# A change to a kernel

A Trainium2 kernel in raw Bass. Each change is traced through the code before it is run; then its result is given, and at the end why.

## The inputs

From the reference program:

~~~python
kernel_name = 'mk_adj_preln_d1_adj_512_c73bf2'
_drawn_inputs = setup_inputs
def setup_inputs(seed: int = 0):
    np.random.seed(seed)
    _w = jnp.asarray
    def _rec_inputs():
        import jax
        import jax.numpy as jnp
        _gk = jax.random.key(seed)
        x = -0.0002928 + 1 * jax.random.normal(jax.random.fold_in(_gk, 1), (16, 1024, 512), jnp.float32)
        _w = (1.0 + jnp.arange(1024, dtype=jnp.float32)) ** -0.5
        _w = _w / _w.mean()
        _pij = jnp.clip(0.0078125 * _w[:, None] * _w[None, :], 0.0, 1.0)
        _a = jax.random.uniform(jax.random.fold_in(_gk, 2), (1024, 1024)) < _pij
        _a = jnp.logical_or(_a, jnp.eye(1024, dtype=bool))
        _af = _a.astype(jnp.float32)
        adj = _af
        return x, adj
    x, adj = _rec_inputs()
    def _L0_gnn_setup():
        import jax, jax.numpy as jnp
        import numpy as np
        B, N, D = (4, 2048, 512)
        H, HD = (8, 64)
        key = jax.random.key(seed)
        ks = jax.random.split(key, 6)
        x = jax.random.normal(ks[0], (B, N, D), dtype=jnp.float32)
        adj = (jax.random.uniform(ks[1], (N, N)) < 0.1).astype(jnp.float32)
        adj = jnp.maximum(adj, jnp.eye(N, dtype=jnp.float32))
        s = 0.02
        Wq = jax.random.normal(ks[2], (D, H * HD), dtype=jnp.float32) * s
        Wk = jax.random.normal(ks[3], (D, H * HD), dtype=jnp.float32) * s
        Wv = jax.random.normal(ks[4], (D, H * HD), dtype=jnp.float32) * s
        bq = jnp.zeros((H * HD,), dtype=jnp.float32)
        bk = jnp.zeros((H * HD,), dtype=jnp.float32)
        bv = jnp.zeros((H * HD,), dtype=jnp.float32)
        return {'x': x, 'adj': adj, 'Wq': Wq, 'bq': bq, 'Wk': Wk, 'bk': bk, 'Wv': Wv, 'bv': bv}
    _L0_gnn_all = _L0_gnn_setup()
    _L0_gnn_in = {k: v for k, v in _L0_gnn_all.items() if k in ('Wq', 'bq', 'Wk', 'bk', 'Wv', 'bv', )}
    del _L0_gnn_all
    return {
        "x": x,
        "adj": adj,
        "L0_gnn_Wq": _L0_gnn_in["Wq"],
        "L0_gnn_bq": _L0_gnn_in["bq"],
        "L0_gnn_Wk": _L0_gnn_in["Wk"],
        "L0_gnn_bk": _L0_gnn_in["bk"],
        "L0_gnn_Wv": _L0_gnn_in["Wv"],
        "L0_gnn_bv": _L0_gnn_in["bv"],
    }
def setup_inputs(seed=0):
    import zlib
    import numpy as np
    out = dict(_drawn_inputs(seed))
    spreads = {'L0_gnn_bq': (0.0, 0.8), 'L0_gnn_bk': (0.0, 0.8), 'L0_gnn_bv': (0.0, 0.1)}
    factors = {'L0_gnn_Wq': 7.476, 'L0_gnn_Wk': 6.99}
    for name, (base, spread) in spreads.items():
        noise = np.random.default_rng([zlib.crc32(name.encode()), seed]).standard_normal(out[name].shape)
        drawn = base * np.exp(spread * noise) if base else spread * noise
        out[name] = jnp.asarray(drawn.astype(out[name].dtype))
    for name, factor in factors.items():
        out[name] = (out[name] * factor).astype(out[name].dtype)
    return out
~~~

## The kernel

This version passes the check below. Parts that the changes do not touch are left out, as marked.

~~~python
from contextlib import ExitStack
import numpy as np
import concourse.bass as bass
from concourse import mybir
F32 = mybir.dt.float32
F32R = mybir.dt.float32r
BF16 = mybir.dt.bfloat16
ALU = mybir.AluOpType
ACT = mybir.ActivationFunctionType
AX = mybir.AxisListType
P = 128
B, N, D, H = 16, 1024, 512, 8
HD = D // H
C = D // P
NB = N // P
PAIRS = H // 2
GROUPS = 2 * H
GB = NB // 2
UNITS = GROUPS * NB
SBLOCKS = H * NB
SCALE = float(HD) ** -0.5
EPS = 1e-5
MASKED = 1.0e9
HALF = N // 2
RING = 8
LEAD = 5
LAG = 2
QK_SLOTS = ((4, 6), (8, 9), (12, 14), (16, 17))
QK_START = {32 * p + s: (p, k) for p in range(PAIRS) for k, (s, _) in enumerate(QK_SLOTS)}
QK_AT = {32 * p + s: (p, k) for p in range(PAIRS) for k, (_, s) in enumerate(QK_SLOTS)}
HT_SLOTS = (83, 84, 86, 88, 92, 94, 96, 103)
HT_AT = {s: t for t, s in enumerate(HT_SLOTS)}
STATS_AT = {s - 4: t for t, s in enumerate(HT_SLOTS)}
V_FROM = UNITS - 6
V_AT = {V_FROM + j: (1, j) for j in range(6)} | {0: (0, 6), 1: (0, 7)}
V_SPLIT_AT = {s + 1: v for s, v in V_AT.items() if s + 1 < UNITS} | {0: (0, 5)}
XLN = 3
XLN_USES = [len(range(r, NB, XLN)) for r in range(XLN)]
def some(n):
    return not (isinstance(n, int) and n <= 0)
def adj_preln_kernel(nc, x, adj, Wq, bq, Wk, bk, Wv, bv, out):
    with ExitStack() as ctx:
        def sb(name, shape, dt=F32):
            return ctx.enter_context(nc.sbuf_tensor(name, shape, dt))
        def sem(name):
            return ctx.enter_context(nc.semaphore(name))
        wqk_dram = nc.dram_tensor("wqk_split", [PAIRS, P, 2 * C * 2 * P], F32, kind="Internal").ap()
        probs = sb("probs", [P, RING, N])
        mask = sb("mask", [P, NB, N], BF16)
        hT = sb("hT", [P, 2, C, N], F32R)
        vs = sb("vs", [P, NB, H, 2 * HD], F32R)
# ... lines 52 to 57 left out
        wv = sb("wv", [P, 2, C, D], F32R)
        wqk = sb("wqk", [P, 2, C, 2, P], F32R)
        pT = sb("pT", [P, 2, 2, GB * P], F32R)
        oT = sb("oT", [P, GB * P])
        xres = sb("xres", [P, 2, NB, P])
        xln = sb("xln", [P, XLN, D])
        proj = sb("proj", [P, HALF])
        vb = sb("vb", [P, D])
        bv_all = sb("bv_all", [P, D])
        bqk = sb("bqk", [P, 2, PAIRS])
        ident = sb("ident", [P, P])
        yparts = sb("yparts", [P, GB, 2, HD])
        y = sb("y", [P, GB, HD])
        negmax = sb("negmax", [P, RING])
        rowsum = sb("rowsum", [P, 2 * RING])
        rinv = sb("rinv", [P, 2, GB])
        bn = sb("bn", [P, XLN, nc.vector.BN_STATS_DIM])
        mv = sb("mv", [P, XLN, 2])
        rstd = sb("rstd", [P, XLN])
        negmean = sb("negmean", [P, XLN])
        minus_half = sb("minus_half", [P, 1])
        stage = probs[:, 0:6, :].rearrange("p a n -> p (a n)").rearrange(
            "p (w c n) -> p w c n", w=3, c=C)
        wqk_stage = vs[:, :, :, :].rearrange("p a h d -> p (a h d)").rearrange(
            "p (r w c l n) -> p r w c l n", r=PAIRS, w=2, c=C, l=2)
        S = ctx.enter_context(nc.psum_tensor("S", [P, 2, N], F32))
        T = ctx.enter_context(nc.psum_tensor("T", [P, 2, GB * P], F32))
        O = ctx.enter_context(nc.psum_tensor("O", [P, GB * P], F32))
        misc = ctx.enter_context(nc.psum_tensor("misc", [P, D], F32))
        w_in, adj_in, b_in = sem("w_in"), sem("adj_in"), sem("b_in")
        wv_split, wqk_split, wqk_stored = sem("wv_split"), sem("wqk_split"), sem("wqk_stored")
        w_hi, w_used = sem("w_hi"), sem("w_used")
        mask_made, mask_zero, consts, ident_zero = sem("mask_made"), sem("mask_zero"), sem("consts"), sem("ident_zero")
        bias_made = sem("bias_made")
        wqk_in = sem("wqk_in")
        xln_in = [sem(f"xln_in{r}") for r in range(XLN)]
        xres_in = [sem(f"xres_in{r}") for r in range(2)]
        stored = [sem(f"stored{r}") for r in range(2)]
        bn_done, mv_done, ln_part, ln_done = sem("bn_done"), sem("mv_done"), sem("ln_part"), sem("ln_done")
        h_turned, h_hi, h_lo = sem("h_turned"), sem("h_hi"), sem("h_lo")
        qk_mm, qk_evac, qk_ready = sem("qk_mm"), sem("qk_evac"), sem("qk_ready")
        qk_high, k_own, k_natural = sem("qk_high"), sem("k_own"), sem("k_natural")
        v_mm, v_biased, v_hi, v_ready = sem("v_mm"), sem("v_biased"), sem("v_hi"), sem("v_ready")
# ... lines 101 to 103 left out
        o_copied, o_turned, y_summed, y_scaled, y_added = (
            sem("o_copied"), sem("o_turned"), sem("y_summed"), sem("y_scaled"), sem("y_added"))
        dve_passed, gp_passed, sp_passed = sem("dve_passed"), sem("gp_passed"), sem("sp_passed")
        block = ctx.enter_context(nc.Block())
        def qk_buffers(pair, second):
            if not second:
                return qA[:, :], k1A[:, :], k2A[:, :]
            r = pair % 2
            return qB[:, r, :], k1B[:, r, :], k2B[:, r, :]
        def before(b, slot, is_y, last):
            uses = []
            for s in range(slot + 1):
                if s in V_AT and not (last and s >= V_FROM):
# ... lines 117 to 120 left out
                    uses.append((s, False, qk_evac, 4 * (PAIRS * b + p + 1) + k + 1))
                if s in HT_AT and not last:
                    uses.append((s, False, h_lo, NB * (b + 1) + HT_AT[s] + 1))
                if s % NB == LAG:
                    uses.append((s, True, y_copied, GROUPS * b + s // NB))
            at = [n for n, use in enumerate(uses) if use[:2] == (slot, is_y)][0]
            if at == 0:
                return v_biased, NB * b + 6
            return uses[at - 1][2:]
        @block.sync
        def _(sp):
            def load_xln(b, t):
                sp.sem_inc(sp_passed)
                sp.dma_start(xln[:, t % XLN, :], x[b, t * P:(t + 1) * P, :]).then_inc(xln_in[t % XLN], 16)
            def load_xres(b, p):
                sp.sem_inc(sp_passed)
                src = x[b].rearrange("(i t) c -> t i c", t=P)[:, :, p * P:(p + 1) * P]
                sp.dma_start(xres[:, p % 2], src).then_inc(xres_in[p % 2], 16)
            def load_wqk(p):
                sp.dma_start(wqk[:].rearrange("p w c l n -> p (w c l n)").bitcast(F32),
                             wqk_dram[p]).then_inc(wqk_in, 16)
            def store(b, p):
                sp.sem_inc(sp_passed)
                dst = out[b].rearrange("(i t) c -> t i c", t=P)[:, :, p * P:(p + 1) * P]
                sp.dma_start(dst, xres[:, p % 2]).then_inc(stored[p % 2], 16)
            for t in range(XLN):
                sp.dma_start(xln[:, t, :], x[0, t * P:(t + 1) * P, :]).then_inc(xln_in[t], 16)
            for w, src in enumerate((Wq, Wk, Wv)):
                sp.dma_start(stage[:, w], src.rearrange("(c p) n -> p c n", p=P)).then_inc(w_in, 16)
            for w, src in enumerate((bq, bk)):
                sp.dma_start(bqk[:, w, :], src.rearrange("(r p) -> p r", p=P),
                             allow_slow_non_contiguous=True).then_inc(b_in, 16)
            sp.dma_start(bv_all[:], bv.partition_broadcast(P)).then_inc(b_in, 16)
            sp.wait_ge(wqk_split, 4)
            sp.dma_start(wqk_dram.rearrange("r p n -> p r n"),
                         wqk_stage.rearrange("p r w c l n -> p r (w c l n)").bitcast(F32)).then_inc(wqk_stored, 16)
            sp.wait_ge(w_used, 1)
            sp.dma_start(probs[:, :, :], adj.rearrange("(i p) n -> p i n", p=P)).then_inc(adj_in, 16)
            sp.wait_ge(wqk_stored, 16)
            load_wqk(0)
            for t in range(XLN, NB):
                sp.wait_ge(h_turned, t - XLN + 1)
                load_xln(0, t)
            for p in range(2):
                load_xres(0, p)
            sp.wait_ge(qk_mm, 4)
            load_wqk(1)
            def body(b, first=False, last=False):
                for p in range(PAIRS):
                    if not (first and p == 0):
# ... lines 171 to 184 left out
                        load_wqk((p + 2) % PAIRS)
                    if last:
                        continue
                    if p == 1:
                        sp.wait_ge(h_turned, NB * (b + 1))
                        for t in range(XLN):
                            load_xln(b + 1, t)
                    if p == 2:
# ... lines 193 to 204 left out
        def _(gp):
            gp.memset(ident[:], 0.0).then_inc(ident_zero, 1)
            gp.memset(minus_half[:], -0.5).then_inc(ident_zero, 1)
            gp.wait_ge(ident_zero, 2)
            gp.affine_select(out=ident[:], in_=ident[:], compare_op=ALU.not_equal, fill=1.0, base=0,
                             pattern=[[-1, P]], channel_multiplier=1).then_inc(consts, 1)
            def normalise(b, t):
                r, n = t % XLN, NB * b + t
                gp.wait_ge(mv_done, n + 1)
                gp.sem_inc(gp_passed)
                gp.tensor_scalar(rstd[:, r:r + 1], mv[:, r, 1:2], EPS, None, ALU.add).then_inc(ln_part, 1)
                gp.tensor_scalar(negmean[:, r:r + 1], mv[:, r, 0:1], -1.0, None, ALU.mult).then_inc(ln_part, 1)
                gp.wait_ge(ln_part, 3 * n + 2)
                gp.tensor_tensor(rstd[:, r:r + 1], rstd[:, r:r + 1], minus_half[:], ALU.pow).then_inc(ln_part, 1)
                gp.wait_ge(ln_part, 3 * n + 3)
                gp.sem_inc(gp_passed)
                gp.tensor_scalar(xln[:, r, :], xln[:, r, :], negmean[:, r:r + 1], rstd[:, r:r + 1],
                                 ALU.add, ALU.mult).then_inc(ln_done, 1)
            def split_v(b, j):
                gp.wait_ge(v_hi, NB * b + j + 1)
                v3 = vs[:, j, :, :].bitcast(F32)
                gp.tensor_tensor(vs[:, j, :, HD:], vb[:].rearrange("p (h d) -> p h d", h=H),
                                 v3[:, :, :HD], ALU.subtract).then_inc(v_ready, 1)
            def k_low(b, p, k):
# ... lines 229 to 231 left out
                for second in range(2):
                    _, k1, k2 = qk_buffers(p, second)
                    rows = slice(HD * second, HD * second + HD)
                    gp.tensor_tensor(k2[rows, cols], proj[rows, :], k1[rows, cols].bitcast(F32),
                                     ALU.subtract).then_inc(k_natural, 1)
                    gp.wait_ge(k_natural, n + 1 + second)
                gp.sem_inc(gp_passed)
            def finish(b, g):
                n, p = GROUPS * b + g, (g // 4) % 2
                if some(n):
                    gp.wait_ge(y_added, n)
                gp.wait_ge(y_copied, n + 1)
                gp.tensor_tensor(y[:], yparts[:, :, 0], yparts[:, :, 1], ALU.add).then_inc(y_summed, 1)
                gp.wait_ge(inverted, n + 1)
                gp.wait_ge(y_summed, n + 1)
                gp.tensor_tensor(y[:], y[:], rinv[:, g % 2, :].unsqueeze(2).to_broadcast([P, GB, HD]),
                                 ALU.mult).then_inc(y_scaled, 1)
                gp.wait_ge(y_scaled, n + 1)
                if g % 4 == 0:
                    gp.wait_ge(xres_in[p], 16 * (2 * b + (g // 8) + 1))
                cols = HD * ((g // 2) % 2)
                dst = xres[:, p, GB * (g % 2):GB * (g % 2) + GB, cols:cols + HD]
                gp.tensor_tensor(dst, dst, y[:], ALU.add).then_inc(y_added, 1)
            for t in range(NB):
                normalise(0, t)
            for k in (0, 2):
                k_low(0, 0, k)
            for j in range(5):
                split_v(0, j)
            def body(b, first=False, last=False):
                for u in range(UNITS):
                    if u in STATS_AT and not last:
                        normalise(b + 1, STATS_AT[u])
                    if u in V_SPLIT_AT and not (last and u > V_FROM):
                        nxt, j = V_SPLIT_AT[u]
                        split_v(b + nxt, j)
                    if u - 1 in QK_AT and QK_AT[u - 1][1] % 2 == 0 and not (
                            last and QK_AT[u - 1][0] == PAIRS - 1):
                        k_low(b, QK_AT[u - 1][0] + 1, QK_AT[u - 1][1])
                    if u % NB == LAG and not (first and u == LAG):
                        if u == LAG:
                            finish(b - 1, GROUPS - 1)
                        else:
                            finish(b, u // NB - 1)
# ... lines 276 to 281 left out
        def _(pe):
            def turn_h(b, t, free=None):
                pe.wait_ge(ln_done, NB * b + t + 1)
                if free:
                    pe.wait_ge(*free)
                for c in range(C):
                    mm = pe.transpose(misc[:, c * P:(c + 1) * P], xln[:, t % XLN, c * P:(c + 1) * P], ident[:])
                mm.then_inc(h_turned, 1)
            def project_qk(b, p, k, part, free=None):
                w, half = 1 - k % 2, k // 2
                pair = PAIRS * b + p
                cols = slice(half * HALF, (half + 1) * HALF)
                if part == 0:
                    pe.wait_ge(h_lo, NB * (b + p // PAIRS) + GB * (half + 1))
                    pe.wait_ge(wqk_in, 16 * (pair + 1))
                    pe.wait_ge(*free)
                parts = [(c, wl, hl) for c in range(C) for wl, hl in ((0, 0), (0, 1), (1, 0))]
                count = len(parts) // 2
                for n in range(part * count, (part + 1) * count):
                    c, wl, hl = parts[n]
                    mm = pe.matmul(misc[:], wqk[:, w, c, wl, :], hT[:, hl, c, cols],
                                   start=n == 0, stop=n == len(parts) - 1)
                if part == 1:
                    mm.then_inc(qk_mm, 1)
            def project_v(b, j, free):
                pe.wait_ge(h_lo, NB * (b + 1))
                pe.wait_ge(*free)
                if isinstance(b, int) and b == 0:
                    pe.wait_ge(wv_split, 1)
                parts = [(c, wl, hl) for c in range(C) for wl, hl in ((0, 0), (1, 0), (0, 1))]
                for n, (c, wl, hl) in enumerate(parts):
                    mm = pe.matmul(misc[:], hT[:, hl, c, j * P:(j + 1) * P], wv[:, wl, c, :],
                                   start=n == 0, stop=n == len(parts) - 1)
                mm.then_inc(v_mm, 1)
# ... lines 316 to 376 left out
            for k in range(4):
                project_qk(0, 0, k, 0, (qk_evac, k) if k else (h_lo, NB))
                project_qk(0, 0, k, 1)
            for s in range(LEAD):
                score(0, s)
            for j in range(6):
                project_v(0, j, (v_biased, j) if j else (qk_evac, 4))
            def body(b, first=False, last=False):
                for u in range(UNITS):
                    if u % NB == LAG:
                        fill(b, u, last)
                        turn_probs(b, u)
                        score_ahead(b, u, last)
                        contract(b, u - LAG)
# ... lines 391 to 410 left out
        def _(act):
# ... lines 412 to 417 left out
            def copy_y(b, g):
                n = GROUPS * b + g
                act.wait_ge(o_turned, n + 1)
                if some(n):
                    act.wait_ge(y_summed, n)
                act.copy(yparts[:].rearrange("p i l d -> p (i l d)"), misc[:]).then_inc(y_copied, 1)
            def probs_hi(b, u):
                n = UNITS * b + u
# ... lines 426 to 438 left out
            def evacuate_qk(b, p, k):
                w, pair = 1 - k % 2, PAIRS * b + p
                act.wait_ge(qk_mm, 4 * pair + k + 1)
                if some(4 * pair + k):
                    act.wait_ge(qk_ready, 4 * pair + k)
                if k % 2:
                    act.wait_ge(k_natural, 4 * pair + k + 1)
                act.activation(proj[:], misc[:], ACT.Identity, bias=bqk[:, w, p % PAIRS:p % PAIRS + 1],
                               scale=-SCALE if w == 0 else 1.0).then_inc(qk_evac, 1)
            def high(b, p, k, second):
                cols = slice(k // 2 * HALF, (k // 2 + 1) * HALF)
                q, k1, _ = qk_buffers(p, second)
                at = HD if second else 0
                if not second:
                    act.wait_ge(qk_evac, 4 * (PAIRS * b + p) + k + 1)
                if k % 2:
                    act.copy(q[at:at + HD, cols], proj[at:at + HD, :]).then_inc(qk_high, 1)
                else:
                    act.copy(k1[HD - at:2 * HD - at, cols], proj[at:at + HD, :]).then_inc(qk_high, 1)
            def h_high(b, t):
                act.wait_ge(h_turned, NB * b + t + 1)
                act.activation(hT[:, 0, :, t * P:(t + 1) * P], misc[:].rearrange("p (c n) -> p c n", c=C),
                               ACT.Relu).then_inc(h_hi, 1)
            def v_high(b, j):
                act.wait_ge(v_biased, NB * b + j + 1)
                used = UNITS * (b - 1) + UNITS - NB + j + 1
                if some(used):
                    act.wait_ge(contracted, used)
                act.copy(vs[:, j, :, :HD], vb[:].rearrange("p (h d) -> p h d", h=H)).then_inc(v_hi, 1)
# ... lines 468 to 471 left out
                evacuate_qk(0, 0, k)
                high(0, 0, k, 0)
                high(0, 0, k, 1)
            for s in range(LEAD - 1):
                exponential(0, s)
            act.wait_ge(wqk_stored, 16)
            for j in range(5):
                v_high(0, j)
            def body(b, first=False, last=False):
                for u in range(UNITS):
                    if u == 1 and not first:
# ... lines 483 to 513 left out
        def _(dve):
            def stats(b, t):
                r, n = t % XLN, NB * b + t
                dve.wait_ge(xln_in[r], 16 * (XLN_USES[r] * b + t // XLN + 1))
                if some(n - XLN + 1):
                    dve.wait_ge(ln_done, n - XLN + 1)
                dve.bn_stats(bn[:, r, :], xln[:, r, :]).then_inc(bn_done, 1)
                dve.wait_ge(bn_done, n + 1)
                dve.sem_inc(dve_passed)
                dve.bn_aggr(mv[:, r, :], bn[:, r, :]).then_inc(mv_done, 1)
            def h_low(b, t):
                dve.wait_ge(h_hi, NB * b + t + 1)
                cols = slice(t * P, (t + 1) * P)
                dve.scalar_tensor_tensor(hT[:, 1, :, cols], misc[:].rearrange("p (c n) -> p c n", c=C), 0.0,
                                         hT[:, 0, :, cols].bitcast(F32), ALU.max, ALU.subtract).then_inc(h_lo, 1)
            def k_high(b, p, k):
# ... lines 530 to 532 left out
                for second in range(2):
                    _, k1, _ = qk_buffers(p, second)
                    rows = slice(HD * second, HD * second + HD)
                    dve.tensor_copy(k1[rows, cols], proj[rows, :]).then_inc(k_own, 1)
            def low_across(b, p, k, second):
                n = 4 * (PAIRS * b + p) + k
                cols = slice(k // 2 * HALF, (k // 2 + 1) * HALF)
                q, k1, k2 = qk_buffers(p, second)
                hi, lo = (q, q) if k % 2 else (k1, k2)
                at = HD if second else 0
                if k % 2:
                    dve.wait_ge(qk_high, 2 * n + 1 + second)
                else:
                    dve.wait_ge(k_own, n + 1 + second)
                    if second:
                        dve.wait_ge(qk_high, 2 * n + 2)
                        dve.wait_ge(k_natural, n + 2)
                done = dve.tensor_tensor(lo[HD - at:2 * HD - at, cols], proj[at:at + HD, :],
                                         hi[at:at + HD, cols].bitcast(F32), ALU.subtract)
                if second:
                    done.then_inc(qk_ready, 1)
            def bias_v(b, j):
                n = NB * b + j
                dve.wait_ge(v_mm, n + 1)
                if some(n):
                    dve.wait_ge(v_ready, n)
                dve.tensor_tensor(vb[:], misc[:], bv_all[:], ALU.add).then_inc(v_biased, 1)
            def shift(b, s):
                n = SBLOCKS * b + s
                dve.wait_ge(scored, n + 1)
                dve.sem_inc(dve_passed)
                dve.tensor_tensor_reduce(S[:, s % 2, :], S[:, s % 2, :], mask[:, s % NB, :], 1.0,
                                         3.0e38, ALU.add, ALU.min,
                                         negmax[:, s % RING:s % RING + 1]).then_inc(shifted, 1)
# ... lines 567 to 570 left out
            def invert(b, g):
                n, r = GROUPS * b + g, g % 2
                if some(n - 1):
                    dve.wait_ge(y_added, n - 1)
                dve.wait_ge(exped, GB * (n + 1))
                at = GB * g % (2 * RING)
                dve.reciprocal(rinv[:, r, :], rowsum[:, at:at + GB]).then_inc(inverted, 1)
            dve.wait_ge(b_in, 48)
            dve.tensor_scalar(bqk[:, 0, :], bqk[:, 0, :], -SCALE, None, ALU.mult).then_inc(bias_made, 1)
            dve.wait_ge(w_in, 48)
            for w in range(2):
                src = stage[:, w].rearrange("p c (r n) -> p c r n", r=PAIRS)
                for r in range(PAIRS):
                    hi = dve.tensor_copy(wqk_stage[:, r, w, :, 0, :], src[:, :, r, :])
                hi.then_inc(w_hi, 1)
            dve.tensor_copy(wv[:, 0], stage[:, 2]).then_inc(w_hi, 1)
            dve.wait_ge(w_hi, 3)
            for w in range(2):
                src = stage[:, w].rearrange("p c (r n) -> p c r n", r=PAIRS)
                for r in range(PAIRS):
                    lo = dve.tensor_tensor(wqk_stage[:, r, w, :, 1, :], src[:, :, r, :],
                                           wqk_stage[:, r, w, :, 0, :].bitcast(F32), ALU.subtract)
                lo.then_inc(wqk_split, 2)
            dve.tensor_tensor(wv[:, 1], stage[:, 2], wv[:, 0].bitcast(F32), ALU.subtract).then_inc(wv_split, 1)
            dve.wait_ge(wv_split, 1)
            dve.sem_inc(w_used, 1)
            for t in range(NB):
                stats(0, t)
                if t >= 1:
                    h_low(0, t - 1)
            h_low(0, NB - 1)
            dve.wait_ge(adj_in, 16)
            for i in range(NB):
                last = dve.tensor_scalar(mask[:, i, :], probs[:, i, :], 0.0, MASKED, ALU.is_equal, ALU.mult)
            last.then_inc(mask_made, 1)
            dve.wait_ge(mask_made, 1)
            for k in range(4):
                if k % 2 == 0:
                    k_high(0, 0, k)
                low_across(0, 0, k, 0)
                low_across(0, 0, k, 1)
            for s in range(LEAD):
                shift(0, s)
            for j in range(6):
                bias_v(0, j)
            def body(b, first=False, last=False):
                for u in range(UNITS):
                    if u == LAG and not first:
                        invert(b - 1, GROUPS - 1)
                    if u > LAG and u % NB == LAG:
                        invert(b, u // NB - 1)
                    v_now = u in V_AT and not (last and u >= V_FROM)
                    if v_now and u % NB == LAG:
                        bias_v(b + V_AT[u][0], V_AT[u][1])
                    probs_low(b, u)
                    s = u // 2 + LEAD
                    if u % 2 == 0 and s < SBLOCKS:
                        shift(b, s)
                    if u % 2 == 0 and s >= SBLOCKS and not last:
                        shift(b + 1, s - SBLOCKS)
                    if v_now and u % NB != LAG:
                        bias_v(b + V_AT[u][0], V_AT[u][1])
                    for ago in range(1, 4):
                        if u - ago in QK_AT and not (last and QK_AT[u - ago][0] == PAIRS - 1):
                            p, k = QK_AT[u - ago]
                            if ago == 1 and k % 2 == 0:
                                k_high(b, p + 1, k)
                            second = ago - 1 if k % 2 else ago - 2
                            if second in (0, 1):
                                low_across(b, p + 1, k, second)
                    if u - 1 in HT_AT and not last:
                        h_low(b + 1, HT_AT[u - 1])
                    if u in STATS_AT and not last:
                        stats(b + 1, STATS_AT[u])
            body(0, first=True)
# ... lines 646 to 649 left out
_INS = ["x", "adj", "L0_gnn_Wq", "L0_gnn_bq", "L0_gnn_Wk", "L0_gnn_bk", "L0_gnn_Wv", "L0_gnn_bv"]
def kernel(**inputs):
# ... lines 652 to 655 left out
    for name in _INS:
        a = np.ascontiguousarray(inputs[name])
        arrays[f"in_{name}"] = a
        args.append(nc.dram_tensor(f"in_{name}", a.shape, mybir.dt.from_np(a.dtype), kind="ExternalInput").ap())
    args.append(nc.dram_tensor("out_0", (B, N, D), F32, kind="ExternalOutput").ap())
# ... lines 661 to 664 left out
~~~

## The check

Each version is built for the chip and then run in the instruction-level simulator with its race detector on. The run must end, and the outputs must be finite and agree with the reference within bounds. A version can fail by a data race, a semaphore race, a deadlock, NaN or inf, wrong values, a read of memory that it has not written, or a refusal by the build. The simulator fills memory that was never written with NaN and refuses most reads of bytes that still belong to an earlier tile.

## Change 1, to the kernel above

~~~diff
--- before.py
+++ after.py
@@ -28,12 +28,14 @@
 QK_SLOTS = ((4, 6), (8, 9), (12, 14), (16, 17))
 QK_START = {32 * p + s: (p, k) for p in range(PAIRS) for k, (s, _) in enumerate(QK_SLOTS)}
 QK_AT = {32 * p + s: (p, k) for p in range(PAIRS) for k, (_, s) in enumerate(QK_SLOTS)}
-HT_SLOTS = (83, 84, 86, 88, 92, 94, 96, 103)
+HT_SLOTS = (83, 85, 87, 89, 91, 93, 95, 97)
 HT_AT = {s: t for t, s in enumerate(HT_SLOTS)}
-STATS_AT = {s - 4: t for t, s in enumerate(HT_SLOTS)}
-V_FROM = UNITS - 6
-V_AT = {V_FROM + j: (1, j) for j in range(6)} | {0: (0, 6), 1: (0, 7)}
-V_SPLIT_AT = {s + 1: v for s, v in V_AT.items() if s + 1 < UNITS} | {0: (0, 5)}
+NORM_AT = {s - 3: t for t, s in enumerate(HT_SLOTS)}
+STATS_AT = {10 * t + 3: t for t in range(NB)}
+V_FROM = UNITS - 5
+V_EARLY = UNITS - V_FROM
+V_AT = {V_FROM + j: (1, j) for j in range(V_EARLY)} | {0: (0, 5), 1: (0, 6), 3: (0, 7)}
+V_SPLIT_AT = {s + 1: v for s, v in V_AT.items() if s + 1 < UNITS} | {0: (0, V_EARLY - 1)}
 XLN = 3
 XLN_USES = [len(range(r, NB, XLN)) for r in range(XLN)]
 def some(n):
@@ -61,32 +63,35 @@
         oT = sb("oT", [P, GB * P])
         xres = sb("xres", [P, 2, NB, P])
         xln = sb("xln", [P, XLN, D])
-        proj = sb("proj", [P, HALF])
+        proj = sb("proj", [P, 2, HALF])
         vb = sb("vb", [P, D])
         bv_all = sb("bv_all", [P, D])
         bqk = sb("bqk", [P, 2, PAIRS])
         ident = sb("ident", [P, P])
         yparts = sb("yparts", [P, GB, 2, HD])
-        y = sb("y", [P, GB, HD])
         negmax = sb("negmax", [P, RING])
         rowsum = sb("rowsum", [P, 2 * RING])
         rinv = sb("rinv", [P, 2, GB])
         bn = sb("bn", [P, XLN, nc.vector.BN_STATS_DIM])
-        mv = sb("mv", [P, XLN, 2])
-        rstd = sb("rstd", [P, XLN])
-        negmean = sb("negmean", [P, XLN])
+        mv = sb("mv", [P, NB, 2])
+        rstd = sb("rstd", [P, NB])
+        negmean = sb("negmean", [P, NB])
         minus_half = sb("minus_half", [P, 1])
         stage = probs[:, 0:6, :].rearrange("p a n -> p (a n)").rearrange(
             "p (w c n) -> p w c n", w=3, c=C)
-        wqk_stage = vs[:, :, :, :].rearrange("p a h d -> p (a h d)").rearrange(
-            "p (r w c l n) -> p r w c l n", r=PAIRS, w=2, c=C, l=2)
+        wqk_stage = vs[:, 0:6, :, :].rearrange("p a h d -> p (a h d)").rearrange(
+            "p (r w c l n) -> p r w c l n", r=PAIRS - 1, w=2, c=C, l=2)
+        x0 = [probs[:, 6:8, :].rearrange("p a (t n) -> p (a t) n", n=D),
+              xres[:, :, :, :].rearrange("p a i c -> p (a i c)").rearrange("p (t n) -> p t n", n=D)]
         S = ctx.enter_context(nc.psum_tensor("S", [P, 2, N], F32))
         T = ctx.enter_context(nc.psum_tensor("T", [P, 2, GB * P], F32))
         O = ctx.enter_context(nc.psum_tensor("O", [P, GB * P], F32))
         misc = ctx.enter_context(nc.psum_tensor("misc", [P, D], F32))
-        w_in, adj_in, b_in = sem("w_in"), sem("adj_in"), sem("b_in")
+        w_in, adj_in = [sem(f"w_in{w}") for w in range(3)], [sem(f"adj_in{i}") for i in range(4)]
+        x0_in, b_in = [sem(f"x0_in{i}") for i in range(2)], sem("b_in")
         wv_split, wqk_split, wqk_stored = sem("wv_split"), sem("wqk_split"), sem("wqk_stored")
-        w_hi, w_used = sem("w_hi"), sem("w_used")
+        w0_split = sem("w0_split")
+        w_hi = sem("w_hi")
         mask_made, mask_zero, consts, ident_zero = sem("mask_made"), sem("mask_zero"), sem("consts"), sem("ident_zero")
         bias_made = sem("bias_made")
         wqk_in = sem("wqk_in")
@@ -110,6 +115,8 @@
                 return qA[:, :], k1A[:, :], k2A[:, :]
             r = pair % 2
             return qB[:, r, :], k1B[:, r, :], k2B[:, r, :]
+        def x_tile(b, t):
+            return xln[:, t % XLN, :] if some(b) else x0[t // GB][:, t % GB, :]
         def before(b, slot, is_y, last):
             uses = []
             for s in range(slot + 1):
@@ -121,11 +128,11 @@
                     uses.append((s, False, qk_evac, 4 * (PAIRS * b + p + 1) + k + 1))
                 if s in HT_AT and not last:
                     uses.append((s, False, h_lo, NB * (b + 1) + HT_AT[s] + 1))
-                if s % NB == LAG:
+                if s % NB == LAG and some(GROUPS * b + s // NB):
                     uses.append((s, True, y_copied, GROUPS * b + s // NB))
             at = [n for n, use in enumerate(uses) if use[:2] == (slot, is_y)][0]
             if at == 0:
-                return v_biased, NB * b + 6
+                return v_biased, NB * b + V_EARLY
             return uses[at - 1][2:]
         @block.sync
         def _(sp):
@@ -143,27 +150,35 @@
                 sp.sem_inc(sp_passed)
                 dst = out[b].rearrange("(i t) c -> t i c", t=P)[:, :, p * P:(p + 1) * P]
                 sp.dma_start(dst, xres[:, p % 2]).then_inc(stored[p % 2], 16)
-            for t in range(XLN):
-                sp.dma_start(xln[:, t, :], x[0, t * P:(t + 1) * P, :]).then_inc(xln_in[t], 16)
-            for w, src in enumerate((Wq, Wk, Wv)):
-                sp.dma_start(stage[:, w], src.rearrange("(c p) n -> p c n", p=P)).then_inc(w_in, 16)
+            for i in range(2):
+                src = x[0, i * HALF:(i + 1) * HALF].rearrange("(t p) n -> p t n", p=P)
+                sp.dma_start(x0[i], src).then_inc(x0_in[i], 16)
+            for w, src in ((1, Wk), (0, Wq), (2, Wv)):
+                sp.dma_start(stage[:, w], src.rearrange("(c p) n -> p c n", p=P)).then_inc(w_in[w], 16)
             for w, src in enumerate((bq, bk)):
                 sp.dma_start(bqk[:, w, :], src.rearrange("(r p) -> p r", p=P),
                              allow_slow_non_contiguous=True).then_inc(b_in, 16)
             sp.dma_start(bv_all[:], bv.partition_broadcast(P)).then_inc(b_in, 16)
-            sp.wait_ge(wqk_split, 4)
-            sp.dma_start(wqk_dram.rearrange("r p n -> p r n"),
-                         wqk_stage.rearrange("p r w c l n -> p r (w c l n)").bitcast(F32)).then_inc(wqk_stored, 16)
-            sp.wait_ge(w_used, 1)
-            sp.dma_start(probs[:, :, :], adj.rearrange("(i p) n -> p i n", p=P)).then_inc(adj_in, 16)
-            sp.wait_ge(wqk_stored, 16)
-            load_wqk(0)
-            for t in range(XLN, NB):
-                sp.wait_ge(h_turned, t - XLN + 1)
-                load_xln(0, t)
+            adj_blocks = adj.rearrange("(i p) n -> p i n", p=P)
+            def load_adj(i):
+                sp.dma_start(probs[:, 2 * i:2 * i + 2, :], adj_blocks[:, 2 * i:2 * i + 2]).then_inc(adj_in[i], 16)
+            sp.wait_ge(h_turned, GB)
+            load_adj(3)
+            sp.wait_ge(wqk_split, 2)
+            load_adj(0)
+            load_adj(1)
+            sp.dma_start(wqk_dram[0], wqk[:].rearrange("p w c l n -> p (w c l n)").bitcast(F32)
+                         ).then_inc(wqk_stored, 16)
+            sp.dma_start(wqk_dram[1:].rearrange("r p n -> p r n"),
+                         wqk_stage.rearrange("p r w c l n -> p r (w c l n)").bitcast(F32)
+                         ).then_inc(wqk_stored, 16)
+            sp.wait_ge(wv_split, 1)
+            load_adj(2)
+            sp.wait_ge(h_turned, NB)
             for p in range(2):
                 load_xres(0, p)
             sp.wait_ge(qk_mm, 4)
+            sp.wait_ge(wqk_stored, 32)
             load_wqk(1)
             def body(b, first=False, last=False):
                 for p in range(PAIRS):
@@ -185,8 +200,15 @@
                         load_wqk((p + 2) % PAIRS)
                     if last:
                         continue
+                    if p < 2:
+                        for t in range(p * GB, (p + 1) * GB):
+                            if t < XLN:
+                                sp.wait_ge(h_turned, NB * (b + 1))
+                            else:
+                                sp.wait_ge(bn_done, NB * (b + 1) + t - XLN + 1)
+                            load_xln(b + 1, t)
                     if p == 1:
-                        sp.wait_ge(h_turned, NB * (b + 1))
+                        sp.wait_ge(bn_done, NB * (b + 2))
                         for t in range(XLN):
                             load_xln(b + 1, t)
                     if p == 2:
@@ -208,17 +230,22 @@
             gp.wait_ge(ident_zero, 2)
             gp.affine_select(out=ident[:], in_=ident[:], compare_op=ALU.not_equal, fill=1.0, base=0,
                              pattern=[[-1, P]], channel_multiplier=1).then_inc(consts, 1)
-            def normalise(b, t):
-                r, n = t % XLN, NB * b + t
+            def spread(b, t):
+                n = NB * b + t
                 gp.wait_ge(mv_done, n + 1)
                 gp.sem_inc(gp_passed)
-                gp.tensor_scalar(rstd[:, r:r + 1], mv[:, r, 1:2], EPS, None, ALU.add).then_inc(ln_part, 1)
-                gp.tensor_scalar(negmean[:, r:r + 1], mv[:, r, 0:1], -1.0, None, ALU.mult).then_inc(ln_part, 1)
+                gp.tensor_scalar(rstd[:, t:t + 1], mv[:, t, 1:2], EPS, None, ALU.add).then_inc(ln_part, 1)
+                gp.tensor_scalar(negmean[:, t:t + 1], mv[:, t, 0:1], -1.0, None, ALU.mult).then_inc(ln_part, 1)
                 gp.wait_ge(ln_part, 3 * n + 2)
-                gp.tensor_tensor(rstd[:, r:r + 1], rstd[:, r:r + 1], minus_half[:], ALU.pow).then_inc(ln_part, 1)
-                gp.wait_ge(ln_part, 3 * n + 3)
+                gp.tensor_tensor(rstd[:, t:t + 1], rstd[:, t:t + 1], minus_half[:], ALU.pow).then_inc(ln_part, 1)
+            def normalise(b, t):
+                r = t % XLN
+                if some(b):
+                    gp.wait_ge(xln_in[r], 16 * (XLN_USES[r] * (2 * b - 1) + t // XLN + 1))
+                gp.wait_ge(ln_part, 3 * (NB * b + t + 1))
                 gp.sem_inc(gp_passed)
-                gp.tensor_scalar(xln[:, r, :], xln[:, r, :], negmean[:, r:r + 1], rstd[:, r:r + 1],
+                tile = x_tile(b, t)
+                gp.tensor_scalar(tile, tile, negmean[:, t:t + 1], rstd[:, t:t + 1],
                                  ALU.add, ALU.mult).then_inc(ln_done, 1)
             def split_v(b, j):
                 gp.wait_ge(v_hi, NB * b + j + 1)
@@ -232,36 +259,39 @@
                 for second in range(2):
                     _, k1, k2 = qk_buffers(p, second)
                     rows = slice(HD * second, HD * second + HD)
-                    gp.tensor_tensor(k2[rows, cols], proj[rows, :], k1[rows, cols].bitcast(F32),
+                    gp.tensor_tensor(k2[rows, cols], proj[rows, k % 2, :], k1[rows, cols].bitcast(F32),
                                      ALU.subtract).then_inc(k_natural, 1)
                     gp.wait_ge(k_natural, n + 1 + second)
                 gp.sem_inc(gp_passed)
             def finish(b, g):
                 n, p = GROUPS * b + g, (g // 4) % 2
-                if some(n):
-                    gp.wait_ge(y_added, n)
+                y = yparts[:, :, 0]
                 gp.wait_ge(y_copied, n + 1)
-                gp.tensor_tensor(y[:], yparts[:, :, 0], yparts[:, :, 1], ALU.add).then_inc(y_summed, 1)
+                gp.tensor_tensor(y, y, yparts[:, :, 1], ALU.add).then_inc(y_summed, 1)
                 gp.wait_ge(inverted, n + 1)
                 gp.wait_ge(y_summed, n + 1)
-                gp.tensor_tensor(y[:], y[:], rinv[:, g % 2, :].unsqueeze(2).to_broadcast([P, GB, HD]),
+                gp.tensor_tensor(y, y, rinv[:, g % 2, :].unsqueeze(2).to_broadcast([P, GB, HD]),
                                  ALU.mult).then_inc(y_scaled, 1)
                 gp.wait_ge(y_scaled, n + 1)
                 if g % 4 == 0:
                     gp.wait_ge(xres_in[p], 16 * (2 * b + (g // 8) + 1))
                 cols = HD * ((g // 2) % 2)
                 dst = xres[:, p, GB * (g % 2):GB * (g % 2) + GB, cols:cols + HD]
-                gp.tensor_tensor(dst, dst, y[:], ALU.add).then_inc(y_added, 1)
+                gp.tensor_tensor(dst, dst, y, ALU.add).then_inc(y_added, 1)
+            for t in range(NB):
+                spread(0, t)
             for t in range(NB):
                 normalise(0, t)
             for k in (0, 2):
                 k_low(0, 0, k)
-            for j in range(5):
+            for j in range(V_EARLY - 1):
                 split_v(0, j)
             def body(b, first=False, last=False):
                 for u in range(UNITS):
                     if u in STATS_AT and not last:
-                        normalise(b + 1, STATS_AT[u])
+                        spread(b + 1, STATS_AT[u])
+                    if u in NORM_AT and not last:
+                        normalise(b + 1, NORM_AT[u])
                     if u in V_SPLIT_AT and not (last and u > V_FROM):
                         nxt, j = V_SPLIT_AT[u]
                         split_v(b + nxt, j)
@@ -285,7 +315,7 @@
                 if free:
                     pe.wait_ge(*free)
                 for c in range(C):
-                    mm = pe.transpose(misc[:, c * P:(c + 1) * P], xln[:, t % XLN, c * P:(c + 1) * P], ident[:])
+                    mm = pe.transpose(misc[:, c * P:(c + 1) * P], x_tile(b, t)[:, c * P:(c + 1) * P], ident[:])
                 mm.then_inc(h_turned, 1)
             def project_qk(b, p, k, part, free=None):
                 w, half = 1 - k % 2, k // 2
@@ -293,7 +323,10 @@
                 cols = slice(half * HALF, (half + 1) * HALF)
                 if part == 0:
                     pe.wait_ge(h_lo, NB * (b + p // PAIRS) + GB * (half + 1))
-                    pe.wait_ge(wqk_in, 16 * (pair + 1))
+                    if some(pair):
+                        pe.wait_ge(wqk_in, 16 * pair)
+                    else:
+                        pe.wait_ge(w0_split, 2)
                     pe.wait_ge(*free)
                 parts = [(c, wl, hl) for c in range(C) for wl, hl in ((0, 0), (0, 1), (1, 0))]
                 count = len(parts) // 2
@@ -377,14 +410,13 @@
             for k in range(4):
                 project_qk(0, 0, k, 0, (qk_evac, k) if k else (h_lo, NB))
                 project_qk(0, 0, k, 1)
+            for j in range(V_EARLY):
+                project_v(0, j, (v_biased, j) if j else (qk_evac, 4))
             for s in range(LEAD):
                 score(0, s)
-            for j in range(6):
-                project_v(0, j, (v_biased, j) if j else (qk_evac, 4))
             def body(b, first=False, last=False):
                 for u in range(UNITS):
                     if u % NB == LAG:
-                        fill(b, u, last)
                         turn_probs(b, u)
                         score_ahead(b, u, last)
                         contract(b, u - LAG)
@@ -419,7 +451,7 @@
                 n = GROUPS * b + g
                 act.wait_ge(o_turned, n + 1)
                 if some(n):
-                    act.wait_ge(y_summed, n)
+                    act.wait_ge(y_added, n)
                 act.copy(yparts[:].rearrange("p i l d -> p (i l d)"), misc[:]).then_inc(y_copied, 1)
             def probs_hi(b, u):
                 n = UNITS * b + u
@@ -439,11 +471,9 @@
             def evacuate_qk(b, p, k):
                 w, pair = 1 - k % 2, PAIRS * b + p
                 act.wait_ge(qk_mm, 4 * pair + k + 1)
-                if some(4 * pair + k):
-                    act.wait_ge(qk_ready, 4 * pair + k)
-                if k % 2:
-                    act.wait_ge(k_natural, 4 * pair + k + 1)
-                act.activation(proj[:], misc[:], ACT.Identity, bias=bqk[:, w, p % PAIRS:p % PAIRS + 1],
+                if some(4 * pair + k - 1):
+                    act.wait_ge(qk_ready, 4 * pair + k - 1)
+                act.activation(proj[:, k % 2], misc[:], ACT.Identity, bias=bqk[:, w, p % PAIRS:p % PAIRS + 1],
                                scale=-SCALE if w == 0 else 1.0).then_inc(qk_evac, 1)
             def high(b, p, k, second):
                 cols = slice(k // 2 * HALF, (k // 2 + 1) * HALF)
@@ -452,9 +482,9 @@
                 if not second:
                     act.wait_ge(qk_evac, 4 * (PAIRS * b + p) + k + 1)
                 if k % 2:
-                    act.copy(q[at:at + HD, cols], proj[at:at + HD, :]).then_inc(qk_high, 1)
+                    act.copy(q[at:at + HD, cols], proj[at:at + HD, k % 2, :]).then_inc(qk_high, 1)
                 else:
-                    act.copy(k1[HD - at:2 * HD - at, cols], proj[at:at + HD, :]).then_inc(qk_high, 1)
+                    act.copy(k1[HD - at:2 * HD - at, cols], proj[at:at + HD, k % 2, :]).then_inc(qk_high, 1)
             def h_high(b, t):
                 act.wait_ge(h_turned, NB * b + t + 1)
                 act.activation(hT[:, 0, :, t * P:(t + 1) * P], misc[:].rearrange("p (c n) -> p c n", c=C),
@@ -472,11 +502,11 @@
                 evacuate_qk(0, 0, k)
                 high(0, 0, k, 0)
                 high(0, 0, k, 1)
+            act.wait_ge(wqk_stored, 32)
+            for j in range(V_EARLY - 1):
+                v_high(0, j)
             for s in range(LEAD - 1):
                 exponential(0, s)
-            act.wait_ge(wqk_stored, 16)
-            for j in range(5):
-                v_high(0, j)
             def body(b, first=False, last=False):
                 for u in range(UNITS):
                     if u == 1 and not first:
@@ -514,13 +544,14 @@
         def _(dve):
             def stats(b, t):
                 r, n = t % XLN, NB * b + t
-                dve.wait_ge(xln_in[r], 16 * (XLN_USES[r] * b + t // XLN + 1))
-                if some(n - XLN + 1):
-                    dve.wait_ge(ln_done, n - XLN + 1)
-                dve.bn_stats(bn[:, r, :], xln[:, r, :]).then_inc(bn_done, 1)
+                if some(b):
+                    dve.wait_ge(xln_in[r], 16 * (XLN_USES[r] * 2 * (b - 1) + t // XLN + 1))
+                else:
+                    dve.wait_ge(x0_in[t // GB], 16)
+                dve.bn_stats(bn[:, r, :], x_tile(b, t)).then_inc(bn_done, 1)
                 dve.wait_ge(bn_done, n + 1)
                 dve.sem_inc(dve_passed)
-                dve.bn_aggr(mv[:, r, :], bn[:, r, :]).then_inc(mv_done, 1)
+                dve.bn_aggr(mv[:, t, :], bn[:, r, :]).then_inc(mv_done, 1)
             def h_low(b, t):
                 dve.wait_ge(h_hi, NB * b + t + 1)
                 cols = slice(t * P, (t + 1) * P)
@@ -533,7 +564,7 @@
                 for second in range(2):
                     _, k1, _ = qk_buffers(p, second)
                     rows = slice(HD * second, HD * second + HD)
-                    dve.tensor_copy(k1[rows, cols], proj[rows, :]).then_inc(k_own, 1)
+                    dve.tensor_copy(k1[rows, cols], proj[rows, k % 2, :]).then_inc(k_own, 1)
             def low_across(b, p, k, second):
                 n = 4 * (PAIRS * b + p) + k
                 cols = slice(k // 2 * HALF, (k // 2 + 1) * HALF)
@@ -547,7 +578,7 @@
                     if second:
                         dve.wait_ge(qk_high, 2 * n + 2)
                         dve.wait_ge(k_natural, n + 2)
-                done = dve.tensor_tensor(lo[HD - at:2 * HD - at, cols], proj[at:at + HD, :],
+                done = dve.tensor_tensor(lo[HD - at:2 * HD - at, cols], proj[at:at + HD, k % 2, :],
                                          hi[at:at + HD, cols].bitcast(F32), ALU.subtract)
                 if second:
                     done.then_inc(qk_ready, 1)
@@ -577,58 +608,59 @@
                 dve.reciprocal(rinv[:, r, :], rowsum[:, at:at + GB]).then_inc(inverted, 1)
             dve.wait_ge(b_in, 48)
             dve.tensor_scalar(bqk[:, 0, :], bqk[:, 0, :], -SCALE, None, ALU.mult).then_inc(bias_made, 1)
-            dve.wait_ge(w_in, 48)
-            for w in range(2):
-                src = stage[:, w].rearrange("p c (r n) -> p c r n", r=PAIRS)
-                for r in range(PAIRS):
-                    hi = dve.tensor_copy(wqk_stage[:, r, w, :, 0, :], src[:, :, r, :])
-                hi.then_inc(w_hi, 1)
-            dve.tensor_copy(wv[:, 0], stage[:, 2]).then_inc(w_hi, 1)
-            dve.wait_ge(w_hi, 3)
-            for w in range(2):
-                src = stage[:, w].rearrange("p c (r n) -> p c r n", r=PAIRS)
-                for r in range(PAIRS):
-                    lo = dve.tensor_tensor(wqk_stage[:, r, w, :, 1, :], src[:, :, r, :],
-                                           wqk_stage[:, r, w, :, 0, :].bitcast(F32), ALU.subtract)
-                lo.then_inc(wqk_split, 2)
-            dve.tensor_tensor(wv[:, 1], stage[:, 2], wv[:, 0].bitcast(F32), ALU.subtract).then_inc(wv_split, 1)
-            dve.wait_ge(wv_split, 1)
-            dve.sem_inc(w_used, 1)
             for t in range(NB):
                 stats(0, t)
-                if t >= 1:
-                    h_low(0, t - 1)
-            h_low(0, NB - 1)
-            dve.wait_ge(adj_in, 16)
-            for i in range(NB):
-                last = dve.tensor_scalar(mask[:, i, :], probs[:, i, :], 0.0, MASKED, ALU.is_equal, ALU.mult)
-            last.then_inc(mask_made, 1)
-            dve.wait_ge(mask_made, 1)
+            def split_w(w, r):
+                src = stage[:, w, :, r * P:(r + 1) * P]
+                parts = wqk[:, w] if r == 0 else wqk_stage[:, r - 1, w]
+                dve.tensor_copy(parts[:, :, 0, :], src).then_inc(w_hi, 1)
+                return src, parts
+            for rs in ((0,), range(1, PAIRS)):
+                for w in (1, 0):
+                    if 0 in rs:
+                        dve.wait_ge(w_in[w], 16)
+                    for r in rs:
+                        src, parts = split_w(w, r)
+                        dve.wait_ge(w_hi, 1 + (1 - w) + r * 2 if r == 0 else 2 + (1 - w) * (PAIRS - 1) + r)
+                        lo = dve.tensor_tensor(parts[:, :, 1, :], src, parts[:, :, 0, :].bitcast(F32),
+                                               ALU.subtract)
+                    lo.then_inc(w0_split if 0 in rs else wqk_split, 1)
+                if 0 in rs:
+                    for t in range(NB):
+                        h_low(0, t)
+            dve.wait_ge(w_in[2], 16)
+            dve.tensor_copy(wv[:, 0], stage[:, 2]).then_inc(w_hi, 1)
+            dve.wait_ge(w_hi, 2 * PAIRS + 1)
+            dve.tensor_tensor(wv[:, 1], stage[:, 2], wv[:, 0].bitcast(F32), ALU.subtract).then_inc(wv_split, 1)
             for k in range(4):
                 if k % 2 == 0:
                     k_high(0, 0, k)
                 low_across(0, 0, k, 0)
                 low_across(0, 0, k, 1)
+            for j in range(V_EARLY):
+                bias_v(0, j)
+            for i in (3, 0, 1, 2):
+                dve.wait_ge(adj_in[i], 16)
+                dve.tensor_scalar(mask[:, 2 * i:2 * i + 2, :], probs[:, 2 * i:2 * i + 2, :], 0.0, MASKED,
+                                  ALU.is_equal, ALU.mult).then_inc(mask_made, 1)
+            dve.wait_ge(mask_made, 4)
             for s in range(LEAD):
                 shift(0, s)
-            for j in range(6):
-                bias_v(0, j)
             def body(b, first=False, last=False):
                 for u in range(UNITS):
                     if u == LAG and not first:
                         invert(b - 1, GROUPS - 1)
                     if u > LAG and u % NB == LAG:
                         invert(b, u // NB - 1)
-                    v_now = u in V_AT and not (last and u >= V_FROM)
-                    if v_now and u % NB == LAG:
-                        bias_v(b + V_AT[u][0], V_AT[u][1])
                     probs_low(b, u)
+                    if u - 1 in HT_AT and not last:
+                        h_low(b + 1, HT_AT[u - 1])
                     s = u // 2 + LEAD
                     if u % 2 == 0 and s < SBLOCKS:
                         shift(b, s)
                     if u % 2 == 0 and s >= SBLOCKS and not last:
                         shift(b + 1, s - SBLOCKS)
-                    if v_now and u % NB != LAG:
+                    if u in V_AT and not (last and u >= V_FROM):
                         bias_v(b + V_AT[u][0], V_AT[u][1])
                     for ago in range(1, 4):
                         if u - ago in QK_AT and not (last and QK_AT[u - ago][0] == PAIRS - 1):
@@ -638,8 +670,6 @@
                             second = ago - 1 if k % 2 else ago - 2
                             if second in (0, 1):
                                 low_across(b, p + 1, k, second)
-                    if u - 1 in HT_AT and not last:
-                        h_low(b + 1, HT_AT[u - 1])
                     if u in STATS_AT and not last:
                         stats(b + 1, STATS_AT[u])
             body(0, first=True)
~~~

### Trace

1. Hunks in order.
- Constants: HT_SLOTS respaced; NORM_AT = 80, 82, ..., 94; STATS_AT = 3, 13, ..., 73; V_FROM = 123, V_EARLY = 5, V_AT gains slot 3.
- Buffers: proj gets two halves, y goes, mv/rstd/negmean hold NB entries, wqk_stage shrinks to pairs 1..3, x0 lies over probs[6:8] and xres.
- Semaphores: w_in, adj_in and x0_in become lists; w0_split is new; w_used goes.
- `before`: the y use at n = 0 is skipped; the base becomes V_EARLY.
- SP prologue: x0 loads, adj in four parts, two wqk_dram stores, no load_wqk(0).
- SP body: xln loaded for statistics in p 0 and 1, then again for normalising.
- GpSimd: spread split from normalise; y lives in yparts.
- PE: x_tile, the wqk_in/w0_split wait, V before scores, `fill` removed at LAG slots.
- ACT: copy_y waits y_added; evacuate_qk waits qk_ready one lower; v_high before exponential.
- DVE: stats, split order, mask in parts, body order.

2. Does the weight staging fit and count? wqk_stage has 6*8*128 = 6144 elements, and 3*2*4*2*128 = 6144. w_hi reaches 1 (w=1, r=0), 2 (w=0, r=0), 3..5 (w=1, r=1..3), 6..8 (w=0), 9 (wv). The wait gives 1, 2, then `2 + (1 - w) * (PAIRS - 1) + r` = 3..5 and 6..8, then 9. Each wait matches its own copy. wqk_split ends at 2, as SP waits.

3. Are the aliases released in time? stage takes two probs rows per w: w=0 rows 0-1, w=1 rows 2-3, w=2 rows 4-5. load_adj(0) and load_adj(1) follow wqk_split 2; load_adj(2) follows wv_split; load_adj(3) over x0[0] follows h_turned 4; load_xres over x0[1] follows h_turned 8. vs is written by v_high after wqk_stored 32, and load_wqk(1) also follows 32. These accesses are ordered by those lines.

4. Does the prologue finish? DVE runs stats 0..7 on x0_in, splits pair 0, then h_low 0..7, each fed by ACT h_high and PE turn_h. PE projects pair 0 after w0_split 2. evacuate_qk for k=0,1 needs no qk_ready, k=2 needs 1, k=3 needs 2. DVE gets there after wv_split, whose inputs need nothing from PE projections. bias_v(0,4) waits v_ready 4, and GpSimd does split_v 0..3. That closes.

5. Removed `fill` at u % 8 == 2: which slots are lost? QK_START residues are 4, 8, 12, 16; QK_AT 6, 9, 14, 17; HT slots are odd, 83..97, with residues 3, 5, 7, 1; V slots are 123..127, 0, 1, 3. None has residue 2 (32p keeps residues), so nothing is dropped.

6. proj halves: the k write waits qk_ready for k-1 units, meaning the user of the same half two back is done by DVE. The k_natural wait is gone, but low_across for even k with second waits `k_natural, n + 2` before it raises qk_ready, so proj's GpSimd reader is covered to the extent the printed lines show.

7. xln supply for the early statistics. In body(0), DVE reaches u = 3: probs_low(0,3), bias_v(0,7), then `stats(b + 1, STATS_AT[u])` = stats(1, 0). It waits `xln_in[r], 16 * (XLN_USES[r] * 2 * (b - 1) + t // XLN + 1)` = 16 on xln_in[0]. The prologue no longer increments any xln_in; its x loads raise x0_in. The first source is load_xln(1, 0) in the SP body, p = 0, first tile of `if p < 2`. Its own wait, h_turned 8, is already met. What stands before it in SP's program?

8. Directly before, in the same p iteration, come `load_wqk((p + 2) % PAIRS)` and `if last: continue`. The conditions and wait just above are left out. Constraints from printed lines: wqk is one buffer, `sb("wqk", [P, 2, C, 2, P])`, and load_wqk writes all of it. The prologue brings pair 1 only. Pair 2 is needed from QK_START slot 36, and only p = 0 of body(0) can load it, since p = 1 loads pair 3; so this load is not skipped on the first trip. At that time wqk holds pair 1, which PE reads in slots 4..17 of the same body. An ordered kernel must hold load_wqk(2) until pair 1's last projection, as the prologue does with `sp.wait_ge(qk_mm, 4)` before load_wqk(1). The corresponding count here is qk_mm 8. Without such a hold the passing version would overwrite weights in use.

9. Can qk_mm reach 8 while DVE stands at u = 3? Pair 1, k=3 starts in slot 16 and needs misc free, so by `before` it waits for a use after k=2's evacuation (slot 14), or that evacuation itself. evacuate_qk(0,1,2) waits `qk_ready, 4 * pair + k - 1` = 5. qk_ready is 4 after the prologue. The fifth increment is low_across(0,1,0,1), issued by DVE with k even at ago = 3 after slot 6, thus u = 9. DVE is stopped at u = 3, and its instructions behind the wait do not start. So qk_evac stays short and qk_mm stops at 7 at most.

10. The cycle: DVE stats(1,0) waits for xln_in[0]; the load sits behind SP's load_wqk(2); that needs pair 1's fourth projection; PE needs ACT's third evacuation; ACT needs DVE u = 9. Could another queue issue xln? load_xln is called only in the SP block. Could the old version have had this cycle? There the statistics began at slot 79 and the loads came in p = 1, after slot-49 work, so DVE had already passed u = 9. The early statistics slot creates it.

11. Later places, briefly. SP in p = 1 waits bn_done NB*(b+2), met at u = 73; pair 1's store follows, and xres for pair 3 is first needed by finish(b, 12) at u = 106, so that alone would be workable. The xln_in counts for the second pass, `XLN_USES[r] * (2 * b - 1) + t // XLN + 1`, are consistent with 3, 3, 2 loads per pass. In copy_y, y_added n covers the in-place y in yparts.

12. Weighing. No earlier race or bad read shows in the prologue. The cycle of steps 7 to 10 does not depend on timing; its one inferred link is the hold in the left-out SP lines, which the single wqk buffer demands. The forecast is that the run stops in the first batch body, with DVE waiting on xln_in[0] at unit 3.

Verdict before the run: it deadlocks (chance of passing: 7 in 100).

### Result

The version deadlocked.

~~~text
DeadlockException: Deadlock detected!
simulate(): machine quiescent with 18 timeline(s) still parked — deadlock:
  Core 0: DVE waits for SP, SP waits for PE, PE waits for DVE.
  The program has branches, so an instruction said to be still to come may never run.
  Core 0: DVE is stuck at I-10930 (BNStats, kernel.py:551): xln_in0 (Sem121) is 0 and must be >= 16. SP I-81 (DMACopy, kernel.py:141) would add 16, but comes 2 instructions after I-78, where SP is stuck; 11 more instructions would add to it.
  Core 0: SP is stuck at I-78 (DMACopy, kernel.py:147): qk_mm (Sem135) is 4 and must be >= 8. PE I-1705 (Matmult, kernel.py:335) would add 1, but comes 16 instructions after I-1687, where PE is stuck; 43 more instructions would add to it.
  Core 0: PE is st
~~~

## Trying a fix

Steps 7 to 10 found it: xln_in0 is 0 of 16, SP stands before load_wqk's DMA with qk_mm 4 of 8; PE's line is cut. The first three loads are put ahead of that hold. Tile 4, due at unit 43, likely has the same slip at p = 1.

~~~diff
--- before.py
+++ after.py
@@ -182,4 +182,8 @@
             load_wqk(1)
             def body(b, first=False, last=False):
+                if not last:
+                    sp.wait_ge(h_turned, NB * (b + 1))
+                    for t in range(XLN):
+                        load_xln(b + 1, t)
                 for p in range(PAIRS):
                     if not (first and p == 0):
@@ -202,9 +206,6 @@
                         continue
                     if p < 2:
-                        for t in range(p * GB, (p + 1) * GB):
-                            if t < XLN:
-                                sp.wait_ge(h_turned, NB * (b + 1))
-                            else:
-                                sp.wait_ge(bn_done, NB * (b + 1) + t - XLN + 1)
+                        for t in range(XLN * (p + 1), min(XLN * (p + 2), NB)):
+                            sp.wait_ge(bn_done, NB * (b + 1) + t - XLN + 1)
                             load_xln(b + 1, t)
                     if p == 1:
~~~

Tiles 0 to 2 are loaded before the hold, tiles 3 to 5 after it at p = 0, and 6 and 7 at p = 1, ahead of units 63 and 73. Each slot is rewritten only after h_turned or bn_done, and the xln_in totals stay 3, 3, 2 per pass. The left-out reloads at p = 2 and the later slots are the remaining risk; the order looks sound. Chance of passing: 75 in 100.

The patched version passed the check.

The run confirms that both hunks together end the deadlock; the patched version was not run on a chip. It cures the fault by moving three loads ahead of the hold and tiles 4 and 5 from p = 1 to p = 0. The statistics slots stay, and SP now stands in p = 0 until `stats(b + 1, 2)`. The slip at tile 4 guessed at left-out lines, and no run tested the second hunk alone.

## Why change 1 failed

The rule that decides the case, from the code and the message: a wait must not stand ahead of work that its own increment needs, through whatever queues lie between. Before the change the prologue raised `xln_in` itself, and the body's statistics began only after the weight loads of p = 0 and p = 1 had been issued. Each engine follows its own instruction stream, so a chip would hang too.

The trace in hindsight. Steps 7 to 9 decided it. Step 8's count of 8 rested on left-out lines; the message confirms it.

Step 10's "ACT needs DVE u = 9" holds as a need of the fourth projection, but it is not where PE stopped: `qk_mm` was 4, so PE had not finished even pair 1's first projection, and the reported cycle is DVE, SP, PE, without ACT. Step 9's "at most 7" holds as a bound only. Step 12 is false in "its one inferred link is the hold", since the PE link was also inferred.

The trace did not note that `stats(1, 4)` at unit 43 would likely meet the same cycle in p = 1, before slot 49. No run showed that. The patched version loads tile 4 in p = 0, ahead of that place.

To carry over. When a consumer's wait is moved to an earlier slot, find the producer's place in its own queue, list every wait in front of it, and check that none needs work the consumer's engine does after the new slot.
